# A change to a kernel

A Trainium2 kernel in raw Bass for eight cores. Each change is traced through the code before it is run; then its result is given, and at the end why.

## The inputs

From the reference program:

~~~python
kernel_name = 'mk_sandwich_d1_jaxref_1024_7cdbbc'
def setup_inputs(seed: int = 0):
    np.random.seed(seed)
    _w = jnp.asarray
    def _L0_attn_setup():
        import jax, jax.numpy as jnp
        import numpy as np
        KERNEL_SIZE = 16
        def _pad_amounts(kernel_size):
            side = (kernel_size - 1) // 2
            if (kernel_size - 1) % 2:
                return (side, side + 1)
            return (side, side)
        key = jax.random.key(seed)
        k1, k2, k3, k4 = jax.random.split(key, 4)
        B, T, H = (4, 2048, 1024)
        inputs = jax.random.normal(k1, (B, T, H), dtype=jnp.float32)
        w1 = jax.random.normal(k2, (H, H), dtype=jnp.float32) / np.sqrt(H)
        w2 = jax.random.normal(k3, (H, H), dtype=jnp.float32) / np.sqrt(H)
        v = jax.random.normal(k4, (H, 1), dtype=jnp.float32) / np.sqrt(H)
        return {'inputs': inputs, 'w1': w1, 'w2': w2, 'v': v}
    _L0_attn_in = _L0_attn_setup()
    def _L0_ffn_setup():
        import jax, jax.numpy as jnp
        import numpy as np
        H = 1024
        E = 8
        K = 2
        I = 1408
        B, S = (2, 1024)
        def _moe_forward(x, w_router, wg, wu, wd, wg_s, wu_s, wd_s):
            b, s, h = x.shape
            xf = x.reshape(-1, h)
            scores = jax.nn.softmax(xf @ w_router.T, axis=-1)
            topk_w, topk_idx = jax.lax.top_k(scores, K)
            topk_w = topk_w / (topk_w.sum(axis=-1, keepdims=True) + 1e-20)
            cw = (jax.nn.one_hot(topk_idx, E, dtype=xf.dtype) * topk_w[..., None]).sum(axis=1)
            g = jnp.einsum('th,ehi->tei', xf, wg)
            u = jnp.einsum('th,ehi->tei', xf, wu)
            eo = jnp.einsum('tei,eih->teh', jax.nn.silu(g) * u, wd)
            y = jnp.einsum('te,teh->th', cw, eo)
            y = y + jax.nn.silu(xf @ wg_s) * (xf @ wu_s) @ wd_s
            return y.reshape(b, s, h)
        key = jax.random.key(seed)
        ks = jax.random.split(key, 8)
        sc = 0.02
        return {'x': jax.random.normal(ks[0], (B, S, H), dtype=jnp.float32), 'w_router': jax.random.normal(ks[1], (E, H), dtype=jnp.float32) * sc, 'wg': jax.random.normal(ks[2], (E, H, I), dtype=jnp.float32) * sc, 'wu': jax.random.normal(ks[3], (E, H, I), dtype=jnp.float32) * sc, 'wd': jax.random.normal(ks[4], (E, I, H), dtype=jnp.float32) * sc, 'wg_s': jax.random.normal(ks[5], (H, I), dtype=jnp.float32) * sc, 'wu_s': jax.random.normal(ks[6], (H, I), dtype=jnp.float32) * sc, 'wd_s': jax.random.normal(ks[7], (I, H), dtype=jnp.float32) * sc}
    _L0_ffn_in = _L0_ffn_setup()
    _d = {
        "L0_attn_inputs": _L0_attn_in["inputs"],
        "L0_attn_w1": _L0_attn_in["w1"],
        "L0_attn_w2": _L0_attn_in["w2"],
        "L0_attn_v": _L0_attn_in["v"],
        "L0_ffn_w_router": _L0_ffn_in["w_router"],
        "L0_ffn_wg": _L0_ffn_in["wg"],
        "L0_ffn_wu": _L0_ffn_in["wu"],
        "L0_ffn_wd": _L0_ffn_in["wd"],
        "L0_ffn_wg_s": _L0_ffn_in["wg_s"],
        "L0_ffn_wu_s": _L0_ffn_in["wu_s"],
        "L0_ffn_wd_s": _L0_ffn_in["wd_s"],
    }
    _x0 = _d["L0_attn_inputs"]
    _d["L0_attn_inputs"] = jax.random.normal(jax.random.fold_in(jax.random.key(seed), 1), (8, 2048, 1024), dtype=_x0.dtype)
    del _x0
    return _d
~~~

## The kernel

This version passes the check below. Parts that the changes do not touch are left out, as marked.

~~~python
import numpy as np
from contextlib import ExitStack
import concourse.bass as bass
import concourse.mybir as mybir
from concourse.alu_op_type import AluOpType as A
from concourse.bass_utils import run_bass_kernel_spmd
F32 = mybir.dt.float32
BF16 = mybir.dt.bfloat16
F16 = mybir.dt.float16
U32 = mybir.dt.uint32
AX = mybir.AxisListType.X
AF = mybir.ActivationFunctionType
EPS = 1e-5
KW = 16
T, H, I, E = 2048, 1024, 1408, 8
TT = T // 128
HC = H // 128
IC = I // 128
NSP = T // 512
NJ = (2 * T - 1) // 128 + E
# ... lines 21 to 33 left out
M0 = 8
M1 = M0 + NJ
XR = 6
FORDER = [0, 1, 2, 3, 8, 9, 10, 11, 4, 5, 6, 7, 12, 13, 14, 15]
FGROUPS = [(0, 4), (4, 8), (8, 12), (12, 15), (15, 16)]
C_P, C_M, C_LE, C_J, C_E, C_R, C_BASE, C_T, C_BIT, NCST = 0, 1, 17, 81, 120, 128, 136, 144, 160, 168
HG = [(0, 512), (512, 512)]
GW = 4
NARG = 3
XW, PW = 640, 544
NX0 = 9
# ... lines 45 to 50 stand in the diff
    "t_win", "t_q", "t_p", "v_arg", "s_tanh", "t_sc", "v_scf", "t_sct", "v_sct",
    "v_nmx", "s_exp", "v_ub", "t_utr", "v_wtb", "t_band", "v_bev", "s_z", "v_x2", "st_x2",
    "cv_0", "cv_1", "cv_2", "cv_3", "cv_4", "cv_5",
# ... lines 54 to 56 left out
    "v_var3", "s_sqrt3", "v_aff3", "s_xm", "t_xt", "v_xe", "t_lg", "v_lgm", "s_rexp", "v_oh",
    "t_rk", "v_pos", "st_xm0", "st_xm1", "st_xm2", "st_xm3", "st_xm4", "st_xm5", "v_tab", "v_xs0", "ld_iota", "v_ohc", "t_lst", "v_lst", "t_sel", "v_idx",
# ... lines 59 to 68 left out
    for _ in range(n):
        next(gen, None)
def build_program():
# ... lines 72 to 76 left out
    d_wrt = nc.dram_tensor("wrt", [H, E], F32, kind="ExternalInput").ap()
# ... lines 78 to 80 left out
    d_iota = nc.dram_tensor("iota", [128, 128], F32, kind="ExternalInput").ap()
# ... lines 82 to 89 left out
    d_xm = nc.dram_tensor("xm_d", [T, H], BF16, kind="Internal").ap()
    d_ysh = nc.dram_tensor("ysh_d", [M0 * 128, H], F32, kind="Internal").ap()
    d_eo = nc.dram_tensor("eo_d", [NJ * 128, H], F32, kind="Internal").ap()
    with ExitStack() as ctx:
        en = ctx.enter_context
        S = {n: en(nc.semaphore(n)) for n in SEMS}
        idf = en(nc.sbuf_tensor("idf", [128, 128], F32))
        idb = en(nc.sbuf_tensor("idb", [128, 128], BF16))
        trib = en(nc.sbuf_tensor("trib", [128, 128], BF16))
        cst = en(nc.sbuf_tensor("cst_s", [128, NCST], F32))
        onesb = en(nc.sbuf_tensor("onesb", [128, 128], BF16))
        wrt = en(nc.sbuf_tensor("wrtb", [128, HC * E], BF16))
        stat = {k: en(nc.sbuf_tensor("st_" + k, [128, TT], F32))
# ... lines 103 to 107 left out
        with ExitStack() as actx:
            aen = actx.enter_context
            x2 = aen(nc.sbuf_tensor("x2", [128, TT * H], F32))
# ... lines 111 to 148 left out
        ohr = [at(XM0 + 6144 + i * 256, f"ohr{i}", [128, 128], F16) for i in range(4)]
# ... lines 150 to 153 left out
        xmfm = [en(nc.sbuf_tensor(f"xmfm{g}", [128, HC * 512], BF16)) for g in range(NSP)]
        hsh = en(nc.sbuf_tensor("hsh", [128, IC * 512], BF16))
        xm = [en(nc.sbuf_tensor(f"xm{i}", [128, H], BF16)) for i in range(XR)]
        yo = [en(nc.sbuf_tensor(f"yo{i}", [128, H], F32)) for i in range(2)]
        sg = [en(nc.sbuf_tensor(f"sg{i}", [128, 512], BF16)) for i in range(2)]
        fin = {k: en(nc.sbuf_tensor("fin_" + k, [128, TT], F32)) for k in ["m", "r", "a"]}
        fagg = en(nc.sbuf_tensor("fagg", [128, 2], F32))
        cnt = en(nc.sbuf_tensor("cnt", [128, E], F32))
        oh = [en(nc.sbuf_tensor(f"oh{k}", [128, TT * E], F32)) for k in range(2)]
        wk = [en(nc.sbuf_tensor(f"wk{k}", [128, TT], F32)) for k in range(2)]
        posf = [en(nc.sbuf_tensor(f"posf{k}", [128, TT], F32)) for k in range(2)]
        sloti = [en(nc.sbuf_tensor(f"sloti{k}", [128, TT], U32)) for k in range(2)]
        idxx = en(nc.sbuf_tensor("idxx", [128, NJ], U32))
        idxw = en(nc.sbuf_tensor("idxw", [128, NJ], U32))
# ... lines 168 to 178 stand in the diff
        pg = [en(nc.psum_tensor(f"pg{i}", [128, 512], F32)) for i in range(2)]
        pu = [en(nc.psum_tensor(f"pu{i}", [128, 512], F32)) for i in range(2)]
        po = [en(nc.psum_tensor(f"po{i}", [128, 512], F32)) for i in range(2)]
        ptx = en(nc.psum_tensor("ptx", [128, 1024], BF16))
        pth = en(nc.psum_tensor("pth", [128, 512], F32))
        pthb = pth[:, 0:512].bitcast(BF16)
# ... lines 185 to 190 left out
        xm_tp = d_xm.rearrange("(tt p) h -> p tt h", p=128)
# ... lines 192 to 223 left out
        def sync_program(e):
# ... lines 225 to 229 left out
            def store_weights(row, q, sem):
                e.dma_start(out=d_wb[q][row * 128:(row + 1) * 128, :],
                            in_=wbuf[1][:, PBASE[q]:PBASE[q] + PIECE[q]]).then_inc(S[f"{sem}{q}"], 16)
            for tau in range(TT):
                e.wait_ge(S["v_x2"], tau + 1)
                e.dma_start(out=x2_tp[:, tau, :], in_=x2[:, tau * H:(tau + 1) * H]).then_inc(
                    S["st_x2"], 16)
            attention_over(e)
            e.wait_ge(S["s_z"], TT)
            e.dma_start(out=iota[:], in_=d_iota).then_inc(S["ld_iota"], 16)
            for q in range(NP):
# ... lines 241 to 247 stand in the diff
                dst = ysh_tp[:, m, :] if m < M0 else eo_tp[:, block_of(m - M0), :]
                e.dma_start(out=dst, in_=yo[m % 2][:]).then_inc(S[f"st_y{m % 2}"], 16)
# ... lines 250 to 279 left out
        def gpsimd_program(e):
            e.dma_start(out=idb[:], in_=d_id).then_inc(S["ld_const"], 16)
            e.dma_start(out=onesb[:], in_=d_ones).then_inc(S["ld_const"], 16)
            e.dma_start(out=trib[:], in_=d_tri).then_inc(S["ld_const"], 16)
# ... lines 284 to 286 left out
            e.dma_start(out=wrt[:], in_=d_wrt.rearrange("(c p) j -> p c j", p=128)).then_inc(
# ... lines 288 to 297 left out
            def cast_in(b, row, q, sem):
# ... lines 299 to 316 left out
            def load(s, q):
                b, i = buf_of(s), s // 2
                n = 2 * i if i <= 3 else NCAST + 1
                if q == 0 and s % 2 == 0 and i <= 3:
                    for row in (n - 2, n - 1):
                        e.wait_ge(S[f"cv_{row}"], 16 * NP)
                if s == 3:
                    e.wait_ge(S[f"st_l{q}"], 16)
                e.indirect_dma_start(
# ... lines 326 to 329 left out
                    bounds_check=bc_w[n], oob_is_err=False).then_inc(S[f"lw{q}_{b}"], 16)
# ... lines 331 to 334 left out
            e.wait_ge(S["s_xm"], TT)
            e.wait_ge(S["st_x2"], 16 * TT)
# ... lines 337 to 342 stand in the diff
            for q in range(3):
                e.wait_ge(S["t_u"], (IC + 4, IC + 8, N0)[q])
# ... lines 345 to 348 left out
            for i in range(XR):
                e.wait_ge(S[f"st_xm{i}"], 16 * xm_uses(i))
            for j in range(3):
                gather(j)
            e.wait_ge(S["t_o"], 2 * M0)
# ... lines 354 to 356 left out
            for s in range(NJ):
# ... lines 358 to 361 left out
                for q in (0, 1, 3, 2):
                    if q == 3:
                        if s and next_of(s - 1) is not None:
                            e.wait_ge(S["t_o"], 2 * (M0 + s))
# ... lines 366 to 373 left out
                if s == NJ - 2:
                    e.wait_ge(S["t_o"], 2 * (M0 + s))
# ... lines 376 to 388 left out
        def tensor_program(e):
# ... lines 390 to 423 left out
            def score(sp, i):
# ... lines 425 to 434 left out
                r.then_inc(S["t_sc"], 1)
            def turn_scores(sp):
                e.wait_ge(S["v_scf"], sp + 1)
                e.wait_ge(S["v_p"], HC * min(sp + 2, NSP))
# ... lines 439 to 503 left out
            def wait_po(m, hh):
                if 1 <= m <= M1:
# ... lines 506 to 553 stand in the diff
                for ic in range(IC):
                    n = n0 + ic
# ... lines 556 to 560 left out
                    for k in range(HC):
                        o = PBASE[q] + k * w + c0
                        r = e.matmul(pg[n % 2][:, 0:512], wb[:, o:o + 128],
                                     xmfm[g][:, k * 512:(k + 1) * 512],
# ... lines 565 to 573 left out
                    step(slots)
                ld(3)
                e.wait_ge(S["v_h"], n0 + IC)
                for j in range(4):
                    for hh in range(2):
                        wait_po(m0 + j, hh)
                        for ic in range(IC):
                            r = e.matmul(po[hh][:, 0:512],
                                         hsh[:, ic * 512 + j * 128: ic * 512 + (j + 1) * 128],
                                         wb[:, DBASE + ic * H + hh * 512: DBASE + ic * H + hh * 512 + 512],
# ... lines 584 to 592 stand in the diff
                pass
            def wait_w(j, q):
                if j == 0:
                    e.wait_ge(S[f"ld_e{q}"], 16)
                elif j < NJ - 1:
                    e.wait_ge(S[f"lw{q}_{j % 2}"], 16 * ((j + 1) // 2))
# ... lines 599 to 628 left out
            def down(j):
                wait_w(j, 3)
                e.wait_ge(S["v_ht"], 3 * j + 3)
                for hh in range(2):
                    wait_po(M0 + j, hh)
# ... lines 634 to 638 left out
            def x_transpose(j):
# ... lines 640 to 642 left out
                else:
                    e.wait_ge(S["v_xe"], TT)
# ... lines 645 to 667 left out
        def scalar_program(e):
            n_sqrt = 0
            def sqrt(ap):
# ... lines 671 to 673 left out
                e.activation(ap, ap, AF.Sqrt).then_inc(S["s_sqrt"], 1)
            def norm1(tau):
                e.wait_ge(S["v_aff"], 1 if tau < NX0 else 2)
                e.activation(xn[:, tau * H:(tau + 1) * H], x2[:, tau * H:(tau + 1) * H],
                             AF.Identity, bias=stat["a1"][:, tau:tau + 1],
                             scale=stat["r1"][:, tau:tau + 1]).then_inc(S["s_xn"], 1)
            def query(sp, c):
                n = sp * HC + c
                e.wait_ge(S["t_q"], n + 1)
                e.activation(qw[sp % 2][:, c * 512:(c + 1) * 512], pq[0][:, 0:512],
                             AF.Identity).then_inc(S["s_q"], 1)
# ... lines 685 to 690 left out
            def norm2(tau):
                e.wait_ge(S["v_aff"], 3 + tau // 4)
                z = bbuf[:, (tau % 4) * H:(tau % 4 + 1) * H]
                e.activation(z, z, AF.Identity, bias=stat["a2"][:, tau:tau + 1],
                             scale=stat["r2"][:, tau:tau + 1]).then_inc(S["s_z"], 1)
# ... lines 696 to 700 left out
            for sp in range(NSP):
                for i in range(NQ):
# ... lines 703 to 705 left out
                    if sp == 0:
                        if i == 17:
                            sqrt(stat["r1"][:, NX0:TT])
                        if 18 <= i < 18 + TT - NX0:
                            norm1(NX0 + i - 18)
                    else:
                        if i == 4:
                            weights(sp - 1)
                        if i == 21:
                            sqrt(stat["r2"][:, sp * 4 - 4:sp * 4])
                        if 25 <= i <= 28:
# ... lines 717 to 751 stand in the diff
                    e.wait_ge(S["v_h"], n - 1)
                e.activation(sg[n % 2][:, 0:w], pg[n % 2][:, 0:w], AF.Silu).then_inc(S["s_silu"], 1)
            def evict(m):
                if m >= 2:
                    e.wait_ge(S[f"st_y{m % 2}"], 16 * (m // 2))
                for hh in range(2):
# ... lines 758 to 766 stand in the diff
                    step(slots)
                for j in range(4):
                    evict(4 * g + j)
                    step(slots)
            for _ in slots:
                pass
            for j in range(NJ):
                silu(N0 + 3 * j, CH[0][1])
                silu(N0 + 3 * j + 1, CH[1][1])
                if j:
                    evict(M0 + j - 1)
                silu(N0 + 3 * j + 2, CH[2][1])
            evict(M0 + NJ - 1)
            def last_root(f):
                for n, (lo, hi) in enumerate(FGROUPS):
                    if f == hi - 1:
                        e.wait_ge(S["v_varf"], f + 1)
                        e.activation(fin["r"][:, lo:hi], fin["r"][:, lo:hi], AF.Sqrt).then_inc(
                            S["s_sqrtf"], 1)
            def last_norm(f):
                e.wait_ge(S["v_afff"], group_of(f) + 1)
                e.activation(yb[f % 8][:], yb[f % 8][:], AF.Identity, bias=fin["a"][:, f:f + 1],
                             scale=fin["r"][:, f:f + 1]).then_inc(S["s_norm"], 1)
# ... lines 790 to 805 left out
        def vector_program(e):
            n_var = 0
            def ln_stats(srcs, mkey, vkey, tau):
                for ci, src in enumerate(srcs):
                    e.bn_stats(bnb[:, ci * 6:(ci + 1) * 6], src)
                e.drain()
                e.bn_aggr(agg[:], bnb[:, 0:12])
                e.drain()
                e.tensor_copy(stat[mkey][:, tau:tau + 1], agg[:, 0:1])
                e.tensor_copy(stat[vkey][:, tau:tau + 1], agg[:, 1:2])
                e.drain()
            def variance(k, lo, hi):
                nonlocal n_var
                n_var += 1
                e.tensor_scalar(stat["r" + k][:, lo:hi], stat["v" + k][:, lo:hi], EPS, None,
                                op0=A.add).then_inc(S["v_var"], 1)
            def affine(k, lo, hi, n):
# ... lines 823 to 826 left out
                e.scalar_tensor_tensor(stat["a" + k][:, lo:hi], stat["m" + k][:, lo:hi], -1.0, rr,
                                       op0=A.mult, op1=A.mult).then_inc(S["v_aff"], 1)
                e.drain()
            def x2_halves(tau):
                return [x2[:, tau * H + s0: tau * H + s0 + wd] for s0, wd in HG]
# ... lines 832 to 853 left out
            def add(sp, i):
# ... lines 855 to 857 left out
                if n >= NARG:
                    e.wait_ge(S["t_sc"], n - NARG + 1)
# ... lines 860 to 862 left out
                e.tensor_tensor(arg[n % NARG].rearrange("p (c t) -> p c t", t=512),
                                pjw3[sp % 2][:, cs, 9 + k:521 + k], qw3[sp % 2][:, cs, :],
                                op=A.add).then_inc(S["v_arg"], 1)
            def take_scores(sp):
                e.wait_ge(S["t_sc"], (sp + 1) * NQ)
# ... lines 868 to 871 left out
            def maxima(sp):
# ... lines 873 to 879 left out
                e.tensor_scalar(smx[:, 4:8], smx[:, 0:4], -1.0, None, op0=A.mult).then_inc(
# ... lines 881 to 899 left out
            def spread(g):
                if g >= 2:
                    e.wait_ge(S["t_utr"], g - 1)
                e.tensor_tensor(uw[g % 2][:, 121:265].rearrange("p (a k) -> p a k", k=KW),
                                rot[0][:, g % 4, 0:KW].unsqueeze(1).to_broadcast([128, 9, KW]),
                                band[:].rearrange("p (a k) -> p a k", k=KW),
                                op=A.mult).then_inc(S["v_ub"], 1)
# ... lines 907 to 918 left out
            def residual(tau):
                e.wait_ge(S["s_z"], tau + 1)
                e.tensor_tensor(x2[:, tau * H:(tau + 1) * H], x2[:, tau * H:(tau + 1) * H],
                                bbuf[:, (tau % 4) * H:(tau % 4 + 1) * H], op=A.add).then_inc(
# ... lines 923 to 937 left out
            for sp in range(NSP):
                for i in range(NQ):
# ... lines 940 to 972 left out
                    if sp + 1 < NSP:
                        if 11 <= i <= 29 and i % 3 == 2:
# ... lines 975 to 980 stand in the diff
            spread(TT - 4)
            for g in range(TT - 4, TT):
# ... lines 983 to 1072 stand in the diff
                    e.tensor_scalar(row, pf, 1.0 / 128, 127.0 / 256, op0=A.mult, op1=A.subtract)
                    e.drain()
                    e.tensor_scalar(row, row, 12582912.0, None, op0=A.add)
                    e.drain()
                    e.tensor_scalar(row, row, 12582912.0, None, op0=A.subtract)
# ... lines 1078 to 1091 stand in the diff
                row, b = tj[:, 2 * NJ:3 * NJ], tj[:, 3 * NJ:4 * NJ]
                e.tensor_scalar(sel[:], row, cst[:, C_P:C_P + 1], None, op0=A.is_equal)
                e.wait_ge(S["t_lst"], 2 * TT)
                e.tensor_copy(lst[:], pth[:, 0:128]).then_inc(S["v_lst"], 1)
                e.drain()
                e.wait_ge(S["t_sel"], 1)
                e.tensor_scalar(b, pth[:, 0:NJ], 0.0, BIG, op0=A.is_equal, op1=A.mult)
                e.drain()
                e.scalar_tensor_tensor(idxx[:], pth[:, 0:NJ], -1.0, b, op0=A.add, op1=A.add).then_inc(
                    S["v_idx"], 1)
                e.drain()
            def tables():
                c, en_, st = te[:, 0:8], te[:, 8:16], te[:, 16:24]
                o3 = tb.rearrange("p (j b) -> p j b", b=E)
                t3 = tb[:, 0:128].rearrange("p (b m) -> p b m", m=16)
# ... lines 1107 to 1113 left out
                t3 = tb[:, 0:64].rearrange("p (b m) -> p b m", m=E)
# ... lines 1115 to 1128 left out
                row, ij = tj[:, 2 * NJ:3 * NJ], tj[:, 3 * NJ:4 * NJ]
# ... lines 1130 to 1161 left out
                e.tensor_scalar(dl, st, 128.0, None, op0=A.mult)
                e.drain()
                e.tensor_tensor(dl, dl, cv(C_BASE, E), op=A.subtract)
                e.drain()
                s3 = tb[:, 0:128].rearrange("p (a b) -> p a b", b=E)
                for k in range(2):
                    e.tensor_tensor(s3, oh[k].rearrange("p (a b) -> p a b", b=E),
                                    dl.unsqueeze(1).to_broadcast([128, TT, E]), op=A.mult)
                    e.drain()
                    e.reduce_sum(tj[:, 0:TT], s3, axis=AX)
                    e.drain()
# ... lines 1173 to 1212 stand in the diff
                e.wait_ge(S["t_u"], n + 1)
                e.tensor_tensor(dst, sg[n % 2][:, 0:w], pu[n % 2][:, 0:w], op=A.mult).then_inc(
                    S["v_h"], 1)
            def h_evict(j, ch):
# ... lines 1217 to 1219 left out
                if ch == 0:
                    e.wait_ge(S["t_o"], 2 * (M0 + j - 1))
                e.tensor_copy(hT[j % 2][:, c0:c0 + w],
                              pthb[:, 0:w]).then_inc(S["v_ht"], 1)
            def x_evict(j):
                e.wait_ge(S["t_xs"], j + 1)
# ... lines 1226 to 1235 stand in the diff
                for ic in range(IC):
                    hidden(g * IC + ic, 512, hsh_at(ic))
                    step(slots)
                for j in range(4):
                    step(slots)
            for _ in slots:
                pass
            x_evict(0)
            for j in range(NJ):
                for ch in range(3):
                    c0, w = CH[ch]
                    if j == 0 and ch == 0:
                        e.wait_ge(S["t_o"], 2 * M0)
# ... lines 1249 to 1258 left out
            def last_mix(f):
# ... lines 1260 to 1277 left out
                e.scalar_tensor_tensor(y[:], b[:], w1, y[:], op0=A.mult, op1=A.add).then_inc(
# ... lines 1279 to 1286 left out
                e.tensor_scalar(fin["r"][:, f:f + 1], fagg[:, 1:2], EPS, None, op0=A.add).then_inc(
                    S["v_varf"], 1)
                e.drain()
            def last_affine(n):
                lo, hi = FGROUPS[n]
# ... lines 1292 to 1295 left out
                e.scalar_tensor_tensor(aa, fin["m"][:, lo:hi], -1.0, rr, op0=A.mult,
                                       op1=A.mult).then_inc(S["v_afff"], 1)
                e.drain()
            def last_add(f):
                e.wait_ge(S["s_norm"], f + 1)
                e.wait_ge(S[f"ld_f{f % 6}"], 16 * (f // 6 + 1))
                e.tensor_tensor(yb[f % 8][:], yb[f % 8][:], x2t[f % 6][:], op=A.add).then_inc(
# ... lines 1303 to 1363 left out
def make_inputs(x_b, w1, w2, v, w_router, pieces):
# ... lines 1365 to 1367 left out
    m = {
# ... lines 1369 to 1374 left out
        "iota": np.tile(np.arange(128, dtype=np.float32), (128, 1)),
# ... lines 1376 to 1400 left out
~~~

## The check

Each version is built for the chip and then run in the instruction-level simulator with its race detector on. The run must end, and the outputs must be finite and agree with the reference within bounds. A version can fail by a data race, a semaphore race, a deadlock, NaN or inf, wrong values, a read of memory that it has not written, or a refusal by the build. The simulator fills memory that was never written with NaN and refuses most reads of bytes that still belong to an earlier tile. The race detector takes semaphore waits and drains, with what follows from them, as order. Queue order serves between TensorE's matmuls and transposes, except in the row-tile case below; on another engine it does not order a compute instruction's write after an earlier compute instruction's read, whatever the distance. It also counts as data races, when nothing orders them, two engines on one PSUM bank and 32-partition quadrant, reads included; two matmuls from different row tiles of one tiling mode into one bank and quadrant; and two Pool instructions in which different Q7 cores both read or both write the same 16 partitions, the cores being counted from each operand's start partition. A wait on an engine's compute instruction covers its earlier compute instructions. Most reads of SBUF or PSUM bytes last written under another tensor's name are refused, padding included.

## Change 1, to the kernel above

~~~diff
--- before.py
+++ after.py
@@ -45,6 +45,13 @@
 WINS = [5, 9, 13, 16]
 NCONST = 6
 NQ = KW * (HC // GW)
+STAT_AT = {k: (6 + k,) for k in range(10)}
+ROOT_AT = {1: 1, 5: 2, 9: 3}
+XM_AT = {3: (4, 5), 4: (6, 7), 7: (8, 9), 8: (10, 11), 11: (12, 13), 12: (14, 15)}
+K_LOGITS, K_SOFT, K_FIRST, K_SECOND, K_WEIGHT, K_PLACE, K_TAB, K_PICK = 14, 14, 15, 16, 17, 18, 21, 28
+PAIR_AT = {19: range(0, 4), 20: range(4, 8), 23: range(8, 12), 24: range(12, 16),
+           25: range(16, 20), 26: range(20, 26), 27: range(26, 32)}
+NSLOT = 2 * (IC + 4)
 SEMS = [
     "ld_x0", "ld_x1", "ld_x2", "ld_x3", "ld_idf", "ld_cst", "ld_const", "ld_w",
     "v_var", "s_sqrt", "v_aff", "s_xn", "v_warm", "v_win", "s_q", "v_p",
@@ -168,11 +175,12 @@
         iota = en(nc.sbuf_tensor("iota_s", [128, 128], F32))
         rowf = [en(nc.sbuf_tensor(f"rowf{k}", [128, TT], F32)) for k in range(2)]
         colf = [en(nc.sbuf_tensor(f"colf{k}", [128, TT], F32)) for k in range(2)]
-        ohc = [en(nc.sbuf_tensor(f"ohc{i}", [128, 128], F16)) for i in range(4)]
+        ohca = en(nc.sbuf_tensor("ohca", [128, 512], F16))
+        ohc = [ohca[:, i * 128:(i + 1) * 128] for i in range(4)]
+        pre = [ohca[:, i * 192:(i + 1) * 192].bitcast(BF16) for i in range(2)]
         lst = en(nc.sbuf_tensor("lst", [128, 128], F16))
         sel = en(nc.sbuf_tensor("sel", [128, NJ], F16))
-        mb = en(nc.sbuf_tensor("mb", [128, 4 * E], BF16))
-        rt = en(nc.sbuf_tensor("rt", [128, 224], F32))
+        rt = en(nc.sbuf_tensor("rt", [128, 352], F32))
         tb = en(nc.sbuf_tensor("tb", [128, NJ * E], F32))
         tj = en(nc.sbuf_tensor("tj", [128, 4 * NJ], F32))
         te = en(nc.sbuf_tensor("te", [128, 64], F32))
@@ -241,7 +249,7 @@
                 e.wait_ge(S[f"ld_s{q}"], 16)
                 store_weights(R_SHARED, q, "st_s")
             for m in range(M1):
-                for q in {M0: (0, 1, 2), M0 + 1: (3,)}.get(m, ()):
+                for q in {M0 - 1: (0,), M0: (1, 2), M0 + 1: (3,)}.get(m, ()):
                     e.wait_ge(S[f"lw{q}_1"], 16)
                     store_weights(R_LAST, q, "st_l")
                 e.wait_ge(S["s_y"], 2 * (m + 1))
@@ -337,6 +345,7 @@
             for q in range(NP):
                 cast_in(0, R_FIRST, q, f"ld_e{q}")
             e.wait_ge(S["t_u"], IC)
+            e.wait_ge(S["t_lg"], 1)
             for i in range(3):
                 r = e.memset(xs[i][:], 0.0)
             r.then_inc(S["v_xs0"], 1)
@@ -506,48 +515,49 @@
                     e.wait_ge(S["s_y"], 2 * (m - 1) + hh + 1)
                 elif m > M1:
                     e.wait_ge(S["v_po"], m - M1)
-            def router(lo, hi):
-                for sp in range(lo, hi):
-                    yield
-                    for tau in range(sp * 4, sp * 4 + 4):
-                        bank = ptx if tau % 2 == 0 else pthb
-                        e.wait_ge(S["s_xm"], tau + 1)
-                        if tau >= 2:
-                            e.wait_ge(S["v_xe"], tau - 1)
-                        if sp:
-                            e.wait_ge(S["v_pos"], sp)
-                        for c in range(HC):
-                            r = e.transpose(bank[:, c * 128:(c + 1) * 128],
-                                            xm[tau % XR][:, c * 128:(c + 1) * 128], idb[:])
-                        r.then_inc(S["t_xt"], 1)
-                        if tau % 2:
-                            yield
-                    e.wait_ge(S["v_xe"], sp * 4 + 4)
-                    for j in range(4):
-                        for k in range(HC):
-                            r = e.matmul(pth[:, j * E:(j + 1) * E],
-                                         xmfm[sp][:, k * 512 + j * 128: k * 512 + (j + 1) * 128],
-                                         wrt[:, k * E:(k + 1) * E], start=(k == 0), stop=(k == HC - 1))
-                    r.then_inc(S["t_lg"], 1)
-                    yield
-                    yield
-                    e.wait_ge(S["v_oh"], sp + 1)
-                    e.matmul(pth[:, 64:96], trib[:], mb[:], start=True, stop=True)
-                    e.matmul(pth[:, 96:128], onesb[:], mb[:], start=True, stop=True).then_inc(
-                        S["t_rk"], 1)
-                    yield
-                if hi == NSP:
-                    yield
-                    e.wait_ge(S["v_pos"], NSP)
-                    for n in range(2 * TT):
-                        e.wait_ge(S["v_ohc"], n + 1)
-                        e.matmul(pth[:, 0:128], ohr[n % 4][:], ohc[n % 4][:], start=(n == 0),
-                                 stop=(n == 2 * TT - 1)).then_inc(S["t_lst"], 1)
-                        if n % 4 == 3:
-                            yield
-                    e.wait_ge(S["v_lst"], 1)
-                    e.matmul(pth[:, 0:NJ], lst[:], sel[:], start=True, stop=True).then_inc(
-                        S["t_sel"], 1)
+            def xm_transpose(tau):
+                bank = ptx if tau % 2 == 0 else pthb
+                e.wait_ge(S["s_xm"], tau + 1)
+                if tau >= 2:
+                    e.wait_ge(S["v_xe"], tau - 1)
+                for c in range(HC):
+                    r = e.transpose(bank[:, c * 128:(c + 1) * 128],
+                                    xm[tau % XR][:, c * 128:(c + 1) * 128], idb[:])
+                r.then_inc(S["t_xt"], 1)
+            def logits():
+                e.wait_ge(S["v_xe"], TT)
+                for tau in range(TT):
+                    for k in range(HC):
+                        o = k * 512 + tau % 4 * 128
+                        r = e.matmul(pth[:, tau * E:(tau + 1) * E], xmfm[tau // 4][:, o:o + 128],
+                                     wrt[:, k * E:(k + 1) * E], start=(k == 0), stop=(k == HC - 1))
+                r.then_inc(S["t_lg"], 1)
+            def ranks():
+                e.wait_ge(S["v_oh"], 1)
+                e.matmul(pth[:, 128:256], trib[:], pre[1][:, 64:192], start=True, stop=False)
+                e.matmul(pth[:, 128:256], onesb[:], pre[0][:, 56:184], start=False, stop=True)
+                e.matmul(pth[:, 256:264], onesb[:], pre[0][:, 184:192], start=True, stop=True).then_inc(
+                    S["t_rk"], 1)
+            def pair(n):
+                e.wait_ge(S["v_pos"], 1)
+                e.wait_ge(S["v_ohc"], n + 1)
+                e.matmul(pth[:, 0:128], ohr[n % 4][:], ohc[n % 4], start=(n == 0),
+                         stop=(n == 2 * TT - 1)).then_inc(S["t_lst"], 1)
+            def pick():
+                e.wait_ge(S["v_lst"], 1)
+                e.matmul(pth[:, 0:NJ], lst[:], sel[:], start=True, stop=True).then_inc(S["t_sel"], 1)
+            def router():
+                for k in range(NSLOT):
+                    for tau in XM_AT.get(k - 1, ()):
+                        xm_transpose(tau)
+                    if k == K_LOGITS:
+                        logits()
+                    if k == K_WEIGHT:
+                        ranks()
+                    for n in PAIR_AT.get(k - 1, ()):
+                        pair(n)
+                    if k == K_PICK + 1:
+                        pick()
                     yield
             def shared(g, n0, m0, b, ld, slots):
                 wb = wbuf[b]
@@ -584,9 +594,10 @@
                                          start=(ic == 0), stop=(ic == IC - 1))
                         r.then_inc(S["t_o"], 1)
                     step(slots)
-            for _ in router(0, 1):
-                pass
-            slots = router(1, NSP)
+            for tau in range(4):
+                xm_transpose(tau)
+            slots = router()
+            e.wait_ge(S["v_xe"], 4)
             shared(0, 0, 0, 1, lambda q: e.wait_ge(S[f"ld_s{q}"], 16), slots)
             shared(1, IC, 4, 1, lambda q: None, slots)
             for _ in slots:
@@ -717,35 +728,40 @@
                             norm2(sp * 4 - 4 + i - 25)
                     if sp + 1 < NSP and 9 <= i <= 30 and i % 3 == 0:
                         query(sp + 1, (i - 9) // 3)
+            def root3(sp):
+                r3 = stat["r3"][:, sp * 4:sp * 4 + 4]
+                e.wait_ge(S["v_var3"], sp + 1)
+                e.activation(r3, r3, AF.Sqrt).then_inc(S["s_sqrt3"], 1)
+            def norm3(tau):
+                e.wait_ge(S["v_aff3"], tau // 4 + 1)
+                if tau >= XR:
+                    e.wait_ge(S[f"st_xm{tau % XR}"], 16 * (tau // XR))
+                    e.wait_ge(S["t_xt"], tau - XR + 1)
+                e.activation(xm[tau % XR][:], x2[:, tau * H:(tau + 1) * H], AF.Identity,
+                             bias=stat["a3"][:, tau:tau + 1],
+                             scale=stat["r3"][:, tau:tau + 1]).then_inc(S["s_xm"], 1)
+                e.wait_ge(S["s_xm"], tau + 1)
+                e.dma_start(out=xm_tp[:, tau, :], in_=xm[tau % XR][:]).then_inc(
+                    S[f"st_xm{tau % XR}"], 16)
+            def router():
+                for k in range(NSLOT):
+                    if k - 1 in ROOT_AT:
+                        root3(ROOT_AT[k - 1])
+                    for tau in XM_AT.get(k, ()):
+                        norm3(tau)
+                    if k == K_SOFT + 1:
+                        e.wait_ge(S["v_lgm"], 1)
+                        e.activation(rt[:, 0:128], rt[:, 0:128], AF.Exp).then_inc(S["s_rexp"], 1)
+                    yield
             weights(NSP - 1)
+            root3(0)
             sqrt(stat["r2"][:, TT - 4:TT])
             for tau in range(TT - 4, TT):
                 norm2(tau)
+            e.wait_ge(S["t_sc"], NSP * NQ)
+            for tau in range(4):
+                norm3(tau)
             attention_over(e)
-            def router(lo, hi):
-                for sp in range(lo, hi):
-                    r3 = stat["r3"][:, sp * 4:sp * 4 + 4]
-                    e.wait_ge(S["v_var3"], sp + 1)
-                    e.activation(r3, r3, AF.Sqrt).then_inc(S["s_sqrt3"], 1)
-                    e.wait_ge(S["v_aff3"], sp + 1)
-                    for tau in range(sp * 4, sp * 4 + 4):
-                        if tau >= XR:
-                            e.wait_ge(S[f"st_xm{tau % XR}"], 16 * (tau // XR))
-                            e.wait_ge(S["t_xt"], tau - XR + 1)
-                        e.activation(xm[tau % XR][:], x2[:, tau * H:(tau + 1) * H], AF.Identity,
-                                     bias=stat["a3"][:, tau:tau + 1],
-                                     scale=stat["r3"][:, tau:tau + 1]).then_inc(S["s_xm"], 1)
-                        e.wait_ge(S["s_xm"], tau + 1)
-                        e.dma_start(out=xm_tp[:, tau, :], in_=xm[tau % XR][:]).then_inc(
-                            S[f"st_xm{tau % XR}"], 16)
-                        if tau % 2:
-                            yield
-                    yield
-                    e.wait_ge(S["v_lgm"], sp + 1)
-                    e.activation(rt[:, 32:64], rt[:, 0:32], AF.Exp).then_inc(S["s_rexp"], 1)
-                    yield
-                    yield
-                    yield
             def silu(n, w):
                 e.wait_ge(S["t_g"], n + 1)
                 if n >= 2:
@@ -758,9 +774,7 @@
                     e.wait_ge(S["t_o"], 2 * m + hh + 1)
                     e.activation(yo[m % 2][:, hh * 512:(hh + 1) * 512], po[hh][:, 0:512],
                                  AF.Identity).then_inc(S["s_y"], 1)
-            for _ in router(0, 1):
-                pass
-            slots = router(1, NSP)
+            slots = router()
             for g in range(2):
                 for ic in range(IC):
                     silu(g * IC + ic, 512)
@@ -975,6 +989,24 @@
                             project(sp + 1, (i - 11) // 3)
                         if i == NQ - 1:
                             project(sp + 1, HC - 1)
+            def stats3(tau):
+                ln_stats(x2_halves(tau), "m3", "v3", tau)
+            def variance3(sp):
+                e.tensor_scalar(stat["r3"][:, sp * 4:sp * 4 + 4], stat["v3"][:, sp * 4:sp * 4 + 4],
+                                EPS, None, op0=A.add).then_inc(S["v_var3"], 1)
+            def affine3(sp):
+                r3, a3 = stat["r3"][:, sp * 4:sp * 4 + 4], stat["a3"][:, sp * 4:sp * 4 + 4]
+                e.wait_ge(S["s_sqrt3"], sp + 1)
+                e.reciprocal(r3, r3)
+                e.drain()
+                e.scalar_tensor_tensor(a3, stat["m3"][:, sp * 4:sp * 4 + 4], -1.0, r3,
+                                       op0=A.mult, op1=A.mult).then_inc(S["v_aff3"], 1)
+            def take_xt(tau):
+                bank = ptx if tau % 2 == 0 else pthb
+                x3 = xmfm[tau // 4].rearrange("p (c t) -> p c t", t=512)
+                j = tau % 4
+                e.wait_ge(S["t_xt"], tau + 1)
+                e.tensor_copy(x3[:, :, j * 128:(j + 1) * 128], bank[:, 0:H]).then_inc(S["v_xe"], 1)
             take_scores(NSP - 1)
             maxima(NSP - 1)
             turn_weights(NSP - 1)
@@ -983,90 +1015,102 @@
                 take_band(g)
                 if g + 1 < TT:
                     spread(g + 1)
+                stats3(g - (TT - 4))
                 stats2(g)
+            variance3(0)
             variance("2", TT - 4, TT)
+            affine3(0)
             affine("2", TT - 4, TT, 2 + NSP)
             for tau in range(TT - 4, TT):
                 residual(tau)
             attention_over(e)
             e.wait_ge(S["s_z"], TT)
             e.wait_ge(S["ld_cst"], 16)
-            e.memset(cnt[:], 0.0)
             def cv(c, n):
                 return cst[:, c:c + n]
-            def stats3(sp):
-                lo = sp * 4
-                for tau in range(lo, lo + 4):
-                    ln_stats(x2_halves(tau), "m3", "v3", tau)
-                e.tensor_scalar(stat["r3"][:, lo:lo + 4], stat["v3"][:, lo:lo + 4], EPS, None,
-                                op0=A.add).then_inc(S["v_var3"], 1)
-            def best(p, k, sp):
-                m, o = rt[:, 160 + 4 * k:164 + 4 * k], oh[k][:, sp * 32:(sp + 1) * 32]
+            def best(p, k):
+                m = rt[:, 256 + 16 * k:272 + 16 * k]
                 p3 = p.rearrange("p (a b) -> p a b", b=E)
-                o3 = o.rearrange("p (a b) -> p a b", b=E)
-                t3 = rt[:, 64:96].rearrange("p (a b) -> p a b", b=E)
-                tm = rt[:, 168:172]
+                o3 = oh[k].rearrange("p (a b) -> p a b", b=E)
+                t3 = tb[:, 0:128].rearrange("p (a b) -> p a b", b=E)
+                tm = rt[:, 288:304]
                 e.reduce_max(m, p3, axis=AX)
                 e.drain()
-                e.tensor_tensor(t3, p3, m.unsqueeze(2).to_broadcast([128, 4, E]), op=A.is_equal)
-                e.drain()
-                e.tensor_tensor(t3, t3, cv(C_R, E).unsqueeze(1).to_broadcast([128, 4, E]), op=A.mult)
+                e.tensor_tensor(t3, p3, m.unsqueeze(2).to_broadcast([128, TT, E]), op=A.is_equal)
+                e.drain()
+                e.tensor_tensor(t3, t3, cv(C_R, E).unsqueeze(1).to_broadcast([128, TT, E]), op=A.mult)
                 e.drain()
                 e.reduce_max(tm, t3, axis=AX)
                 e.drain()
-                e.tensor_tensor(o3, t3, tm.unsqueeze(2).to_broadcast([128, 4, E]), op=A.is_equal)
-                e.drain()
-            def choose(sp):
-                lg3 = pth[:, 0:32].rearrange("p (a b) -> p a b", b=E)
-                l3 = rt[:, 0:32].rearrange("p (a b) -> p a b", b=E)
-                pr, pr3 = rt[:, 32:64], rt[:, 32:64].rearrange("p (a b) -> p a b", b=E)
-                mx, sm = rt[:, 172:176], rt[:, 176:180]
-                e.wait_ge(S["t_lg"], sp + 1)
+                e.tensor_tensor(o3, t3, tm.unsqueeze(2).to_broadcast([128, TT, E]), op=A.is_equal)
+                e.drain()
+            def soft():
+                lg3 = pth[:, 0:128].rearrange("p (a b) -> p a b", b=E)
+                l3 = rt[:, 0:128].rearrange("p (a b) -> p a b", b=E)
+                mx = rt[:, 304:320]
+                e.memset(pre[0][:, 0:64], 0.0)
+                e.memset(pre[1][:, 0:64], 0.0)
+                e.wait_ge(S["t_lg"], 1)
                 e.reduce_max(mx, lg3, axis=AX)
                 e.drain()
-                e.tensor_tensor(l3, lg3, mx.unsqueeze(2).to_broadcast([128, 4, E]),
+                e.tensor_tensor(l3, lg3, mx.unsqueeze(2).to_broadcast([128, TT, E]),
                                 op=A.subtract).then_inc(S["v_lgm"], 1)
-                e.wait_ge(S["s_rexp"], sp + 1)
+            def first():
+                pr3 = rt[:, 0:128].rearrange("p (a b) -> p a b", b=E)
+                sm = rt[:, 320:336]
+                e.wait_ge(S["s_rexp"], 1)
                 e.reduce_sum(sm, pr3, axis=AX)
                 e.drain()
                 e.reciprocal(sm, sm)
                 e.drain()
-                e.tensor_tensor(pr3, pr3, sm.unsqueeze(2).to_broadcast([128, 4, E]), op=A.mult)
-                e.drain()
-                best(pr, 0, sp)
-                e.scalar_tensor_tensor(rt[:, 96:128], oh[0][:, sp * 32:(sp + 1) * 32], -2.0, pr,
+                e.tensor_tensor(pr3, pr3, sm.unsqueeze(2).to_broadcast([128, TT, E]), op=A.mult)
+                e.drain()
+                best(rt[:, 0:128], 0)
+            def second():
+                e.scalar_tensor_tensor(rt[:, 128:256], oh[0][:], -2.0, rt[:, 0:128],
                                        op0=A.mult, op1=A.add)
                 e.drain()
-                best(rt[:, 96:128], 1, sp)
-                e.tensor_tensor(mb[:], oh[0][:, sp * 32:(sp + 1) * 32],
-                                oh[1][:, sp * 32:(sp + 1) * 32], op=A.add).then_inc(S["v_oh"], 1)
-                ws = rt[:, 180:184]
-                e.tensor_tensor(ws, rt[:, 160:164], rt[:, 164:168], op=A.add)
+                best(rt[:, 128:256], 1)
+                e.tensor_tensor(tb[:, 0:128], oh[0][:], oh[1][:], op=A.add)
+                e.tensor_tensor(pre[1][:, 64:192], oh[0][:], oh[1][:], op=A.add)
+                e.drain()
+                e.tensor_copy(pre[0][:, 64:72], tb[:, 0:8])
+                e.tensor_tensor(pre[0][:, 72:192], tb[:, 8:128], tb[:, 0:120], op=A.add)
+                e.drain()
+                e.tensor_copy(tb[:, 128:144], pre[0][:, 64:80])
+                e.tensor_tensor(tb[:, 144:256], pre[0][:, 80:192], pre[0][:, 64:176], op=A.add)
+                e.drain()
+                e.tensor_copy(tb[:, 0:32], tb[:, 128:160])
+                e.tensor_tensor(tb[:, 32:128], tb[:, 160:256], tb[:, 128:224], op=A.add)
+                e.drain()
+                e.tensor_copy(pre[0][:, 64:128], tb[:, 0:64])
+                e.tensor_tensor(pre[0][:, 128:192], tb[:, 64:128], tb[:, 0:64], op=A.add).then_inc(
+                    S["v_oh"], 1)
+                e.drain()
+            def shares():
+                ws = rt[:, 336:352]
+                e.tensor_tensor(ws, rt[:, 256:272], rt[:, 272:288], op=A.add)
                 e.drain()
                 e.tensor_scalar(ws, ws, 1e-20, None, op0=A.add)
                 e.drain()
                 e.reciprocal(ws, ws)
                 e.drain()
                 for k in range(2):
-                    e.tensor_tensor(wk[k][:, sp * 4:sp * 4 + 4], rt[:, 160 + 4 * k:164 + 4 * k], ws,
-                                    op=A.mult)
-                e.drain()
-            def place(sp):
-                e.wait_ge(S["t_rk"], sp + 1)
-                for j in range(4):
-                    e.tensor_tensor(rt[:, 128 + j * E:136 + j * E], pth[:, 64 + j * E:72 + j * E],
-                                    cnt[:], op=A.add)
-                    e.drain()
-                    e.tensor_tensor(cnt[:], cnt[:], pth[:, 96 + j * E:104 + j * E], op=A.add)
-                    e.drain()
-                rk3 = rt[:, 128:160].rearrange("p (a b) -> p a b", b=E)
-                t3 = rt[:, 64:96].rearrange("p (a b) -> p a b", b=E)
-                e.tensor_tensor(rk3, rk3, cv(C_BASE, E).unsqueeze(1).to_broadcast([128, 4, E]), op=A.add)
+                    e.tensor_tensor(wk[k][:], rt[:, 256 + 16 * k:272 + 16 * k], ws, op=A.mult)
+                e.drain()
+            def place():
+                rk = tb[:, 128:256]
+                rk3 = rk.rearrange("p (a b) -> p a b", b=E)
+                t3 = tb[:, 0:128].rearrange("p (a b) -> p a b", b=E)
+                e.wait_ge(S["t_rk"], 1)
+                e.tensor_copy(cnt[:], pth[:, 256:264])
+                e.tensor_tensor(rk3, pth[:, 128:256].rearrange("p (a b) -> p a b", b=E),
+                                cv(C_BASE, E).unsqueeze(1).to_broadcast([128, TT, E]),
+                                op=A.add).then_inc(S["v_pos"], 1)
                 e.drain()
                 for k in range(2):
-                    pf, col, row = [t[k][:, sp * 4:sp * 4 + 4] for t in (posf, colf, rowf)]
-                    e.tensor_tensor(rt[:, 64:96], oh[k][:, sp * 32:(sp + 1) * 32], rt[:, 128:160],
-                                    op=A.mult)
+                    pf, col, row = posf[k][:], colf[k][:], rowf[k][:]
+                    e.tensor_tensor(tb[:, 0:128], oh[k][:], rk, op=A.mult)
                     e.drain()
                     e.reduce_sum(pf, t3, axis=AX)
                     e.drain()
@@ -1078,14 +1122,12 @@
                     e.drain()
                     e.scalar_tensor_tensor(col, row, -128.0, pf, op0=A.mult, op1=A.add)
                     e.drain()
-                e.tensor_copy(rt[:, 192:196], rt[:, 128:132]).then_inc(S["v_pos"], 1)
-                e.drain()
             def pair(n):
                 tau, k = divmod(n, 2)
                 if n >= 4:
                     e.wait_ge(S["t_lst"], n - 3)
                 e.tensor_scalar(ohr[n % 4][:], iota[:], rowf[k][:, tau:tau + 1], None, op0=A.is_equal)
-                e.tensor_scalar(ohc[n % 4][:], iota[:], colf[k][:, tau:tau + 1],
+                e.tensor_scalar(ohc[n % 4], iota[:], colf[k][:, tau:tau + 1],
                                 cst[:, C_T + tau:C_T + tau + 1], op0=A.is_equal, op1=A.mult).then_inc(
                     S["v_ohc"], 1)
             def pick():
@@ -1173,40 +1215,33 @@
                     r = e.tensor_tensor(sloti[k][:], posf[k][:], tj[:, 0:TT], op=A.add)
                     e.drain()
                 r.then_inc(S["v_tab"], 1)
-            def router(lo, hi):
-                for sp in range(lo, hi):
-                    r3, a3 = stat["r3"][:, sp * 4:sp * 4 + 4], stat["a3"][:, sp * 4:sp * 4 + 4]
-                    e.wait_ge(S["s_sqrt3"], sp + 1)
-                    e.reciprocal(r3, r3)
-                    e.drain()
-                    e.scalar_tensor_tensor(a3, stat["m3"][:, sp * 4:sp * 4 + 4], -1.0, r3,
-                                           op0=A.mult, op1=A.mult).then_inc(S["v_aff3"], 1)
-                    yield
-                    x3 = xmfm[sp].rearrange("p (c t) -> p c t", t=512)
-                    for tau in range(sp * 4, sp * 4 + 4):
-                        bank = ptx if tau % 2 == 0 else pthb
-                        j = tau % 4
-                        e.wait_ge(S["t_xt"], tau + 1)
-                        e.tensor_copy(x3[:, :, j * 128:(j + 1) * 128], bank[:, 0:H]).then_inc(
-                            S["v_xe"], 1)
-                        if tau % 2:
-                            yield
-                    choose(sp)
-                    yield
-                    if sp + 1 < NSP:
-                        stats3(sp + 1)
-                    yield
-                    place(sp)
-                    yield
-                if hi == NSP:
-                    e.wait_ge(S["ld_iota"], 16)
-                    tables()
-                    yield
-                    for n in range(2 * TT):
+            def router():
+                for k in range(NSLOT):
+                    if k - 1 in ROOT_AT:
+                        affine3(ROOT_AT[k - 1])
+                    for tau in STAT_AT.get(k, ()):
+                        stats3(tau)
+                    if k in ROOT_AT:
+                        variance3(ROOT_AT[k])
+                    for tau in XM_AT.get(k - 1, ()):
+                        take_xt(tau)
+                    if k == K_SOFT:
+                        soft()
+                    if k == K_FIRST:
+                        first()
+                    if k == K_SECOND:
+                        second()
+                    if k == K_WEIGHT:
+                        shares()
+                    if k == K_PLACE:
+                        place()
+                    if k == K_TAB:
+                        e.wait_ge(S["ld_iota"], 16)
+                        tables()
+                    for n in PAIR_AT.get(k, ()):
                         pair(n)
-                        if n % 4 == 3:
-                            yield
-                    pick()
+                    if k == K_PICK:
+                        pick()
                     yield
             def hidden(n, w, dst):
                 e.wait_ge(S["s_silu"], n + 1)
@@ -1226,10 +1261,13 @@
                 e.tensor_copy(xT[j % 2][:], ptx[:, 0:H]).then_inc(S["v_xt"], 1)
             def hsh_at(ic):
                 return hsh[:, ic * 512:(ic + 1) * 512]
-            stats3(0)
-            for _ in router(0, 1):
-                pass
-            slots = router(1, NSP)
+            stats3(4)
+            take_xt(0)
+            take_xt(1)
+            stats3(5)
+            take_xt(2)
+            take_xt(3)
+            slots = router()
             for g in range(2):
                 if g:
                     e.wait_ge(S["t_o"], 8 * g)
~~~

### Trace

1. The diff, hunk by hunk.
 - Constants: slot tables, and `NSLOT = 2 * (IC + 4)` = 30 with IC = 11.
 - Buffers: the four `ohc` become slices of `ohca` (1024 B, F16). `pre[0]` and `pre[1]` are bf16 views of its columns 0:192 and 192:384. `mb` (64 B) goes and `rt` grows by 512 B.
 - Sync: the q = 0 store of `R_LAST` moves from m = 8 to m = 7.
 - Pool: `wait_ge(S["t_lg"], 1)` is added before the `xs` memset.
 - Tensor: the per-span router becomes slots. Logits of all 16 tiles go to `pth[:, 0:128]`, ranks to `pth[:, 128:264]`.
 - Scalar: `norm3(0..3)` moves before `attention_over`, behind `t_sc`. There is one Exp over 128 columns.
 - Vector: `stats3(0..3)` moves into the band loop. `soft/first/second/shares/place` each run once, and a prefix sum replaces the running `cnt`.

2. Widths. NJ = 4095 // 128 + 8 = 39, so `tb` has 312 columns and uses up to 256 fit. `rt` is 0:128 for probabilities, 128:256 for the masked copy, 256:288 for two maxima, 288:304 tm, 304:320 mx, 320:336 sm, 336:352 ws: exactly 352. The logits and ranks in `pth` end at column 264 of 512. Net SBUF growth is 448 B; the total cannot be formed.

3. Is the scan right? M sits in `tb[:, 0:128]`, 8 columns per tile. Pass one: `pre[0][72:192] = tb[8:128] + tb[0:120]`, shift 1 tile. Pass two: `tb[144:256]` from `pre[0][80:192]` and `[64:176]`, 112 columns each, shift 2. Pass three: `tb[32:128]` from `tb[160:256]` and `[128:224]`, 96 each, shift 4. Pass four: `pre[0][128:192]` from `tb[64:128]` and `[0:64]`, shift 8. The leading parts are copied each time, and a drain separates every pass. The result at column 64 + 8·tau is the inclusive prefix, at most 16, so exact in bf16.

4. The rank matmul takes `pre[0][:, 56:184]`: tile 0 meets columns 56:64, zeroed by `memset(pre[0][:, 0:64], 0.0)`; tile 15 meets 176:184, the prefix through tile 14. That is the exclusive prefix, added to `trib` times `pre[1][:, 64:192]`. Columns 184:192 give the totals for `cnt`, replicated over partitions by `onesb`. So dropping `memset(cnt)` loses nothing.

5. PSUM flags. The first two rank matmuls are a closed group before the third issues `start=True` in the same bank; the Trainium skill's PSUM page says such a start clears bits, not data, so 128:256 stays. Logit groups are likewise sequential. The list accumulation starts at `n == 0`, after the ranks; by the printed slots no other `pth` start falls between pair 0 and pair 31.

6. `pth` between engines. Transposes wait `v_xe >= tau - 1`, the copy of tile tau − 2 in the same bank. Does removing `wait_ge(S["v_pos"], sp)` matter? The logits no longer share time with transposes: `wait_ge(S["v_xe"], TT)` precedes them. Ranks wait `v_oh`, issued after both vector reads of the logits. Pairs wait `v_pos`, whose instruction is the last read of the ranks and comes after the `cnt` copy. Each handover has its semaphore.

7. Slots 0 to 13. Vector has `stats3(6)`, `stats3(7)` at k = 0, 1, then `variance3(1)`; scalar `root3(1)` at k = 2 waits `v_var3 >= 2`; vector `affine3(1)` at k = 2; `norm3(4), norm3(5)` at k = 3; transposes and `take_xt` at k = 4. Last: stats of 15 at k = 9, root at 10, `norm3(14)` at 12 needing `t_xt >= 9` (transpose 8, tensor k = 8), copy at 13. In each slot the waited instruction sits at the same or an earlier slot of another engine. No cycle appears.

8. `shared(1)` reads `xmfm[1]`; the old router waited for those copies. Now tensor slot 14 runs `logits()` with `v_xe >= 16`, before slot 15 where `shared(1)` begins. `shared(0)` has `wait_ge(S["v_xe"], 4)`.

9. Pairs. Vector slot 20, pairs 4..7, wait `t_lst` 1..4, made in tensor slot 20. Suspicion: slot 26 has pairs 20..25 and pair 24 needs `t_lst >= 21`, which tensor makes only in slot 27. Can tensor reach slot 27 while vector stands in 26? Its down phase waits `v_h >= 22`, met by `hidden(21)` in vector slot 25, and `po` through scalar evictions that no longer wait on vector. Pair 20 wants `v_ohc >= 21`, already issued. It proceeds. Pair 31 needs `t_lst >= 28`, tensor slot 28; `pick` needs 32, the same slot. Tensor `pick` is at 29, the last of 30 slots.

10. `pre` and `ohc` share bytes under the one name `ohca`. `pair(0)` overwrites `pre`, read by the rank matmuls; `place` waits `t_rk` at slot 18 and pairs start at 19. The vector's own earlier accesses are drained. `tables` at 21 reuses `tb` after `place` ends, with drains.

11. Softmax. `v_lgm` gates the in-place Exp, `s_rexp` gates `first`. `second` reads drained `oh[0]` and `rt`. `wk` reads 256:288 after drains. Each engine operand starts at partition 0, with one PSUM input at most.

12. Pool memset of `xs`. Logits now read `xmfm[0]` as late as slot 14, after `t_u >= IC`. The addresses of `xs` and `ohr` are left out, but if they lie in `xmfm[0]`, the added `t_lg` wait orders the memset, and vector's own `t_lg` wait orders `ohr`.

13. Sync at m = 7: waits `lw0_1 >= 16` before storing y7. Needs y7: `evict(9)` first. `evict(8)` and shared matmuls up to `t_o` 16 need only y6 and older, so a load gated by t_u or `t_o >= 16` still arrives. `load(3)` waits `st_l0`, so no later increment mixes in.

14. Early `norm3(0..3)`. Its inputs come through `v_aff3`, from `stats3(0..3)`, whose `x2` rows were finished by `residual` many drains earlier. `affine3(0)` waits `s_sqrt3`, given by `root3(0)`, placed before the last `sqrt` just as `variance3(0)` precedes `variance("2")`: no crossing. The `xm` bytes lie over attention buffers whose layout is left out; `wait_ge(S["t_sc"], NSP * NQ)` frees whatever only the scores used. Whether `xm[0..3]` touches anything still live cannot be read from the printed lines.

15. Weighing. No printed line yields a fault: scan, banks, slots and reuse all close. The riskiest new access is the early write of `xm[0..3]`, closed as far as shown by the `t_sc` wait; next is the `pre`/`ohc` overlay, closed by `t_rk`. The forecast is a pass, with a data race at the early `xm` write as the main residual risk.

Verdict before the run: it passes the check (chance of passing: 80 in 100).

### Result

The version passed the check. It also gave the right result on a Trainium2 chip.

## Why change 1 passed

A near version read memory that it had not written, or went out of bounds:

~~~text
RuntimeError: Attempt to read data for sbuf tensor xmfm0 (id: 128) accessed memory that's potentially conflicting with
  - xs0 (line 145, 
~~~

From that version to this one:

~~~diff
--- before.py
+++ after.py
@@ -346,4 +346,5 @@
                 cast_in(0, R_FIRST, q, f"ld_e{q}")
             e.wait_ge(S["t_u"], IC)
+            e.wait_ge(S["t_lg"], 1)
             for i in range(3):
                 r = e.memset(xs[i][:], 0.0)
~~~

The easiest place to break is the life of `xmfm[0]`. The change gathers all logits into one `logits()`, run at `K_LOGITS` = 14, and its first four tiles read `xmfm[0]`, because it takes `xmfm[tau // 4]`. Slots 0 to 10 go with the 11 hidden chunks of `shared(0)` and 11 to 14 with its four output tiles, so these reads come after the eleventh `t_u` count.

Pool's `e.wait_ge(S["t_u"], IC)` therefore no longer proves that `xmfm[0]` is finished with before `e.memset(xs[i][:], 0.0)`. The near version lacked only `e.wait_ge(S["t_lg"], 1)`. Its message, a read of `xmfm0` conflicting with `xs0`, shows that the two names share bytes and that the memset came first; the reader is likely a logits matmul.

With the line, the memset waits for the increment on the last logits matmul. The Trainium skill states that matmuls start and complete in program order, so that count covers all sixteen tiles. The rule that decides the case is the checker's: most reads of bytes last written under another tensor's name are refused. The passing version also ran correctly on a chip; no chip run of the near version is shown.

The trace in hindsight. The forecast was right. Step 12 decided it: it saw logits read `xmfm[0]` as late as slot 14, after `t_u >= IC`, and named the added `t_lg` wait. It rested on left-out addresses ("if they lie in `xmfm[0]`"); the near version's message settles that for `xs0`. Step 15 ranked the early `xm[0..3]` write as the main risk, while the run evidence points to the `xs` memset. Step 14 left the bytes under `xm` open because the layout is left out; the pass shows no conflict there in the simulator, and the chip run gave the right result.

To carry over. When a read is moved later in a kernel whose buffers share bytes under other names, check that the wait guarding the next tenant's first write counts the moved read and not only the old last reader.
